# A change to a kernel

A Trainium2 kernel in raw Bass. Each change is traced through the code before it is run; then its result is given, and at the end why.

## The inputs

From the reference program:

~~~python
kernel_name = 'mk_conv_seq_d1_conv_nhwc512_r2_ec8667'
_drawn_inputs = setup_inputs
def setup_inputs(seed: int=0):
    np.random.seed(seed)
    _w = jnp.asarray
    def _rec_inputs():
        import jax
        import jax.numpy as jnp
        _gk = jax.random.key(seed)
        x = -0.000125 + 0.9999 * jax.random.normal(jax.random.fold_in(_gk, 1), (16, 32, 32, 256), jnp.float32)
        return x
    x = _rec_inputs()
    def _L0_conv_setup():
        import jax, jax.numpy as jnp
        import numpy as np
        C = 256
        def _maxpool2x2(x):
            B, H, W, Cc = x.shape
            return x.reshape(B, H // 2, 2, W // 2, 2, Cc).max(axis=(2, 4))
        key = jax.random.key(seed)
        ks = jax.random.split(key, 6)
        x = jax.random.normal(ks[0], (16, 32, 32, C), dtype=jnp.float32)
        s = lambda k, i, o: jax.random.normal(k, (i, o), dtype=jnp.float32) / np.sqrt(i)
        W_theta = s(ks[1], C, C // 8)
        W_phi = s(ks[2], C, C // 8)
        W_g = s(ks[3], C, C // 2)
        W_o = s(ks[4], C // 2, C)
        gamma = jnp.float32(0.7)
        return {'x': x, 'W_theta': W_theta, 'W_phi': W_phi, 'W_g': W_g, 'W_o': W_o, 'gamma': gamma}
    _L0_conv_all = _L0_conv_setup()
    _L0_conv_in = {k: v for k, v in _L0_conv_all.items() if k in ('W_theta', 'W_phi', 'W_g', 'W_o', 'gamma')}
    del _L0_conv_all
    return {'x': x, 'L0_conv_W_theta': _L0_conv_in['W_theta'], 'L0_conv_W_phi': _L0_conv_in['W_phi'], 'L0_conv_W_g': _L0_conv_in['W_g'], 'L0_conv_W_o': _L0_conv_in['W_o'], 'L0_conv_gamma': _L0_conv_in['gamma']}
def setup_inputs(seed=0):
    import zlib
    import numpy as np
    out = dict(_drawn_inputs(seed))
    spreads = {}
    factors = {}
    for name, (base, spread) in spreads.items():
        noise = np.random.default_rng([zlib.crc32(name.encode()), seed]).standard_normal(out[name].shape)
        drawn = base * np.exp(spread * noise) if base else spread * noise
        out[name] = jnp.asarray(drawn.astype(out[name].dtype))
    for name, factor in factors.items():
        out[name] = (out[name] * factor).astype(out[name].dtype)
    return out
~~~

## The kernel

This version passes the check below. Parts that the changes do not touch are left out, as marked.

~~~python
import concourse.bass as bass
from concourse import mybir
from contextlib import ExitStack
B, H, W, C = 16, 32, 32, 256
P = 128
DK = C // 8
DV = C // 2
Q = H * W
NK = Q // 4
WIN = 4
TILES = Q // P
CC = C // P
KC = NK // P
HALF = Q // 2
HT = TILES // 2
# ... lines 16 to 22 stand in the diff
    ALU = mybir.AluOpType
    ACT = mybir.ActivationFunctionType
    AX = mybir.AxisListType
    ctx = ExitStack()
    with ctx:
        def sb(name, shape, dt=f32):
            return ctx.enter_context(nc.sbuf_tensor(name, shape, dt))
        def bank(name):
            return ctx.enter_context(nc.psum_tensor(name, [P, HALF], f32))
        def sem(name):
# ... lines 33 to 45 stand in the diff
        g_hi, g_lo = sb("g_hi", [P, NK], f32r), sb("g_lo", [P, NK], f32r)
        G_hi, G_lo = sb("G_hi", [P, 3, KC, GW], f32r), sb("G_lo", [P, 3, KC, GW], f32r)
        neg_parts = sb("neg_parts", [P, P])
        neg_hi, neg_lo = sb("neg_hi", [TILES, P], f32r), sb("neg_lo", [TILES, P], f32r)
        e_sb = sb("e_sb", [P, 4, HALF])
        e_hi, e_lo = sb("e_hi", [P, 2, 4, HALF], f32r), sb("e_lo", [P, 2, 4, HALF], f32r)
        r_sum = sb("r_sum", [P, TILES])
        proj = [bank("proj0"), bank("proj1")]
        score = [bank("score0"), bank("score1")]
# ... lines 55 to 62 stand in the diff
            return outb[0] if i < 2 else proj[0] if i == LAST else score[0]
        def out_bank(i, t):
            if i == LAST - 2:
                return (outb[0], outb[1], proj[0])[t % 3]
            if i >= LAST - 1:
                return proj[0] if i < LAST and t == 0 else (shift[1], outb[0], outb[1], shift[0])[t % 4]
            return (outb[0], outb[1], proj[0], proj[1], shift[0], outb[0], outb[1], score[1])[t]
        def shift_bank(i, n):
            if i == LAST:
                return (score[0], score[1], proj[1], score[0])[n]
# ... lines 73 to 79 stand in the diff
        fixed_ready, ident_zero, ident_ready = sem("fixed_ready"), sem("ident_zero"), sem("ident_ready")
        w_hi_ready, w_lo_ready = sem("w_hi_ready"), sem("w_lo_ready")
        wog_ready, wo_hi_ready, wo_lo_ready = sem("wog_ready"), sem("wo_hi_ready"), sem("wo_lo_ready")
        x0_hi_ready = [sem(f"x0_hi_ready{c}") for c in range(CC)]
        x0_lo_ready = sem("x0_lo_ready")
# ... lines 85 to 90 stand in the diff
        score_ready, max_ready = sem("score_ready"), sem("max_ready")
        neg_hi_ready, neg_lo_ready = sem("neg_hi_ready"), sem("neg_lo_ready")
        neg_turned = sem("neg_turned")
        shifted_ready, e_ready, e_lo_ready = sem("shifted_ready"), sem("e_ready"), sem("e_lo_ready")
        out_ready, r_ready, y_ready = sem("out_ready"), sem("r_ready"), sem("y_ready")
        block = ctx.enter_context(nc.Block())
# ... lines 97 to 103 stand in the diff
            return theta[THETA + r:THETA + r + 1, i % 3, :].bitcast(f32).rearrange("r (t n) -> r t n", t=TILES)
        def real(i):
            return 0 <= i < B
# ... lines 107 to 119 stand in the diff
            def store(i, h):
                sp.wait_ge(y_ready, TILES * i + HT * h + HT)
                sp.dma_start(out[i, h], y_sb[:, h]).then_inc(y_out[h], 16)
            sp.dma_start(w_sb[:, :, :], w_proj).then_inc(w_in, 16)
# ... lines 124 to 139 stand in the diff
                        load_t(a + 2, h)
                store(d, 0)
# ... lines 142 to 147 stand in the diff
            store(LAST - 2, 0)
            load_n(LAST, 0)
            max_into_stack(LAST)
            store(LAST - 2, 1)
            load_n(LAST, 1)
            store(LAST - 1, 0)
            store(LAST - 1, 1)
            store(LAST, 0)
            sp.wait_ge(y_ready, TILES * LAST + 6)
            sp.dma_start(out[LAST, 1, :, 0:2, :], y_sb[:, 1, 0:2, :]).then_inc(y_out[1], 16)
            sp.wait_ge(y_ready, TILES * LAST + 8)
            sp.dma_start(out[LAST, 1, :, 3:4, :], y_sb[:, 1, 3:4, :]).then_inc(y_out[1], 16)
            sp.wait_ge(y_out[0], 16 * B)
# ... lines 161 to 167 stand in the diff
                        pe.wait_ge(w_hi_ready, 1)
                    elif n == 1:
                        pe.wait_ge(w_lo_ready, 1)
# ... lines 171 to 212 stand in the diff
                        pe.wait_ge(G_lo_ready, i + 1)
                elif n == 1:
                    if i > 0:
                        pe.wait_ge(neg_lo_ready, i)
                    if i > 1 and i < LAST:
                        pe.wait_ge(y_ready, TILES * (i - 2) + TILES)
                else:
                    pe.wait_ge(max_ready, 4 * i + n - 1)
                for k in range(2):
                    t = 2 * n + k
                    last = nc.tensor.matmul(score[n % 2][:, NK * k:NK * (k + 1)],
                                            theta[0:THETA, i % 3, P * t:P * (t + 1)], phi[0:THETA, i % 3, :],
                                            start=(k == 0), stop=True, skip_group_check=True)
                last.then_inc(score_ready, 1)
            def turn_max(i):
                if i == 0:
                    pe.wait_ge(ident_ready, 1)
                    pe.wait_ge(fixed_ready, 4)
                pe.wait_ge(max_ready, 4 * i + 4)
                nc.tensor.transpose(neg_bank[:, 0:P], neg_parts[:, :], ident[:, :]).then_inc(neg_turned, 1)
            def mix(i):
                if i == 0:
                    pe.wait_ge(wo_lo_ready, 1)
                elif i == 1:
                    pe.wait_ge(G_lo_ready, 1)
                elif i == LAST:
                    pe.wait_ge(y_ready, TILES * (i - 1) + 1)
# ... lines 240 to 244 left out
                for k in range(KC):
                    cells = slice(P * k, P * (k + 1))
                    for g, w in ((g_hi, wo_hi), (g_hi, wo_lo), (g_lo, wo_hi)):
                        last = nc.tensor.matmul(mix_bank(i)[:, C * k:C * (k + 1)], g[:, cells], w[:, :],
                                                start=(n == 0), stop=(n % 3 == 2), skip_group_check=True)
                        n += 1
                last.then_inc(G_ready, 1)
            def shifted(i, n):
                h, k = divmod(n, KC)
                if n == 0:
                    pe.wait_ge(neg_in[i % 3], neg_loads(i))
                if i == LAST:
                    if n == 0:
                        pe.wait_ge(max_ready, 4 * i + 3)
                    elif n == 1:
                        pe.wait_ge(neg_lo_ready, i + 1)
                    elif n == 2:
                        pe.wait_ge(g_pooled, 2 * i + 2)
                    else:
                        pe.wait_ge(e_ready, 4 * i + 1)
                elif n >= 2:
                    pe.wait_ge(e_ready, 4 * i + n - 1)
                elif i == LAST - 1:
                    pe.wait_ge(e_ready, 4 * (i - 1) + n + 3)
                elif i > 0:
                    pe.wait_ge(e_ready, 4 * (i - 1) + n + 3)
                    if n == 0:
                        pe.wait_ge(y_ready, TILES * (i - 1) + 4 + 1)
                else:
                    pe.wait_ge(g_pooled, 2 + n + 1)
                nc.tensor.matmul(shift_bank(i, n)[:, :], phi[0:STACK, i % 3, P * k:P * (k + 1)],
                                 theta[0:STACK, i % 3, HALF * h:HALF * (h + 1)],
                                 start=True, stop=True).then_inc(shifted_ready, 1)
            def output(i, t):
                h, w = divmod(t, HT)
                if t == 0:
# ... lines 281 to 287 stand in the diff
                    pe.wait_ge(y_ready, TILES * (i - 1) + 5 + t + 1)
                elif i == LAST - 1:
                    pe.wait_ge(e_ready, 4 * i + t)
                elif t < 2:
                    if i > 0:
                        pe.wait_ge(y_ready, TILES * (i - 1) + 6 + t + 1)
                elif i == LAST - 2 and t == 2:
                    pe.wait_ge(g_pooled, 2 * LAST + 1)
                elif i == LAST - 2:
                    pe.wait_ge(y_ready, TILES * i + t - 3 + 1)
                elif t < 4:
                    pe.wait_ge(g_pooled, 2 * (i + 2) + t - 1)
                elif t == 4:
                    pe.wait_ge(e_ready, 4 * i + 3)
                elif t < 7:
                    pe.wait_ge(y_ready, TILES * i + t - 5 + 1)
                else:
                    pe.wait_ge(neg_lo_ready, i + 2)
                cells = slice(P * w, P * (w + 1))
                n = 0
                for k in range(KC):
                    if w == 0:
                        pe.wait_ge(e_ready, 4 * i + KC * h + k + 1)
                    for e, G in ((e_hi, G_hi), (e_hi, G_lo), (e_lo, G_hi)):
                        if w == 0 and e is e_lo:
                            pe.wait_ge(e_lo_ready, 4 * i + KC * h + k + 1)
                        last = nc.tensor.matmul(out_bank(i, t)[:, 0:GW], e[:, i % 2, KC * h + k, cells], G[:, i % 3, k, :],
                                                start=(n == 0), stop=(n == 3 * KC - 1))
                        n += 1
                last.then_inc(out_ready, 1)
            def outputs(i, ts):
                for t in ts:
                    output(i, t)
# ... lines 321 to 343 stand in the diff
            mix(1)
            shifted(0, 2)
            values(2, 0)
            scores(1, 2)
            shifted(0, 3)
            values(2, 1)
            scores(1, 3)
# ... lines 351 to 363 stand in the diff
                    outputs(d, (3, 4))
                    mix(a)
                    outputs(d, (5, 6))
                    shifted(b, 0)
                    shifted(b, 1)
                    output(d, 7)
            outputs(LAST - 2, (0, 1))
            turn_max(LAST - 1)
            scores(LAST, 0)
            outputs(LAST - 2, (2, 3))
            scores(LAST, 1)
            output(LAST - 2, 4)
            shifted(LAST - 1, 0)
            shifted(LAST - 1, 1)
            output(LAST - 2, 5)
            scores(LAST, 2)
            scores(LAST, 3)
            shifted(LAST - 1, 2)
            outputs(LAST - 2, (6, 7))
            shifted(LAST - 1, 3)
            turn_max(LAST)
            outputs(LAST - 1, (0, 1, 2, 3))
            shifted(LAST, 0)
            shifted(LAST, 1)
            shifted(LAST, 2)
            mix(LAST)
            output(LAST - 1, 4)
            shifted(LAST, 3)
            outputs(LAST - 1, (5, 6, 7))
            outputs(LAST, range(TILES))
# ... lines 394 to 415 stand in the diff
                    act.wait_ge(G_ready, i)
                nc.scalar.copy(g_hi[:, :], g_max[:, :]).then_inc(g_hi_ready, 1)
            def neg_high(i):
                act.wait_ge(neg_turned, i + 1)
                if i > 0:
                    act.wait_ge(neg_in[(i - 1) % 3], neg_loads(i - 1))
                nc.scalar.copy(neg_hi[:, :], neg_bank[0:TILES, 0:P]).then_inc(neg_hi_ready, 1)
                act.wait_ge(neg_hi_ready, i + 1)
                act.dma_start(max_row(i, 0), neg_hi[:, :].bitcast(f32)).then_inc(neg_in[i % 3], 16)
            def G_high(i):
                act.wait_ge(G_ready, i + 1)
                nc.scalar.copy(G_hi[:, i % 3, :, 0:C],
                               mix_bank(i)[:, :].rearrange("p (k c) -> p k c", k=KC)).then_inc(G_hi_ready, 1)
            def exps(i, n):
                h = n // KC
                act.wait_ge(shifted_ready, 4 * i + n + 1)
                if i >= 2:
                    act.wait_ge(out_ready, TILES * (i - 2) + HT * h + HT)
                nc.scalar.activation(e_hi[:, i % 2, n, :], shift_bank(i, n)[:, :], ACT.Exp)
                if i > 0:
                    act.wait_ge(e_lo_ready, 4 * (i - 1) + n + 1)
# ... lines 437 to 462 stand in the diff
            exps(0, 3)
# ... lines 464 to 473 stand in the diff
                    x_high(a + 1, 1)
                elif a < LAST:
                    x_high(a + 1, 0)
                    x_high(a + 1, 1)
                    g_high(a)
                neg_high(b)
                if a < LAST:
                    G_high(a)
                exps(b, 0)
                exps(b, 1)
            exps(LAST - 1, 2)
            neg_high(LAST)
            exps(LAST - 1, 3)
            g_high(LAST)
            exps(LAST, 0)
            exps(LAST, 1)
            G_high(LAST)
            exps(LAST, 2)
            exps(LAST, 3)
            act.wait_ge(y_ready, TILES * LAST + 7)
            act.dma_start(out[LAST, 1, :, 2:3, :], y_sb[:, 1, 2:3, :]).then_inc(y_out[1], 16)
        @block.gpsimd
        def _(pool):
            nc.gpsimd.memset(e_lo[:, 1, 3, :].bitcast(f32), 0.0).then_inc(warm_ready, 1)
            nc.gpsimd.memset(ident[:, :], 0.0).then_inc(ident_zero, 1)
            pool.wait_ge(ident_zero, 1)
            nc.gpsimd.affine_select(out=ident[:, :], in_=ident[:, :], compare_op=ALU.not_equal, fill=1.0,
# ... lines 501 to 507 stand in the diff
                nc.gpsimd.tensor_tensor(e_lo[:, i % 2, n, :], e_sb[:, n, :], e_hi[:, i % 2, n, :].bitcast(f32),
                                        ALU.subtract).then_inc(e_lo_ready, 1)
            def g_low(i):
                pool.wait_ge(g_hi_ready, i + 1)
                nc.gpsimd.tensor_tensor(g_lo[:, :], g_max[:, :], g_hi[:, :].bitcast(f32),
                                        ALU.subtract).then_inc(g_lo_ready, 1)
            pool.wait_ge(wo_in, 16)
            nc.gpsimd.tensor_scalar(w_og[:, :], wo_sb[:, 0:C], wo_sb[:, C:C + 1], None, ALU.mult).then_inc(wog_ready, 1)
            pool.wait_ge(x0_lo_ready, 2 * CC)
            nc.gpsimd.sem_inc(x_lo_ready, 2)
            x_low(1, 0)
            x_low(1, 1)
            pool.wait_ge(wo_hi_ready, 1)
            nc.gpsimd.tensor_tensor(wo_lo[:, :], w_og[:, :], wo_hi[:, :].bitcast(f32),
                                    ALU.subtract).then_inc(wo_lo_ready, 1)
            g_low(0)
            x_low(2, 0)
            x_low(2, 1)
            g_low(1)
            e_low(0, 0)
            e_low(0, 1)
            for s in range(2, B):
                a, b, d = s, s - 1, s - 2
                e_low(d, 2)
                e_low(d, 3)
                if a == 2:
                    g_low(a)
                    x_low(a + 1, 0)
                    x_low(a + 1, 1)
                elif a < LAST:
                    x_low(a + 1, 0)
                    g_low(a)
                    x_low(a + 1, 1)
                e_low(b, 0)
                e_low(b, 1)
            e_low(LAST - 1, 2)
            e_low(LAST - 1, 3)
            g_low(LAST)
            for n in range(4):
                e_low(LAST, n)
# ... lines 548 to 571 stand in the diff
                    dve.wait_ge(g_lo_ready, i)
                v.tensor_reduce(g_max[:, P * h:P * (h + 1)], value_bank(i, h)[:, :].rearrange("p (w n) -> p n w", w=WIN),
                                AX.X, ALU.max).then_inc(g_pooled, 1)
            def maxima(i, n):
                dve.wait_ge(score_ready, 4 * i + n + 1)
                if n == 0 and i > 0:
                    dve.wait_ge(neg_turned, i)
                v.tensor_reduce(neg_parts[:, 2 * n:2 * n + 2], score[n % 2][:, :].rearrange("p (t k) -> p t k", t=2),
                                AX.X, ALU.max, negate=True).then_inc(max_ready, 1)
            def neg_low(i):
                dve.wait_ge(neg_hi_ready, i + 1)
                if i > 0:
                    dve.wait_ge(neg_in[(i - 1) % 3], neg_loads(i - 1))
                v.tensor_tensor(neg_lo[:, :], neg_bank[0:TILES, 0:P], neg_hi[:, :].bitcast(f32),
                                ALU.subtract).then_inc(neg_lo_ready, 1)
            def G_low(i):
                dve.wait_ge(G_hi_ready, i + 1)
                v.tensor_tensor(G_lo[:, i % 3, :, 0:C], mix_bank(i)[:, :].rearrange("p (k c) -> p k c", k=KC),
                                G_hi[:, i % 3, :, 0:C].bitcast(f32), ALU.subtract).then_inc(G_lo_ready, 1)
            def reciprocal(i, t):
                dve.wait_ge(out_ready, TILES * i + t + 1)
                v.reciprocal(r_sum[:, t:t + 1], out_bank(i, t)[:, C:C + 1]).then_inc(r_ready, 1)
            def finish(i, t):
                h, w = divmod(t, HT)
                if w == 0:
                    dve.wait_ge(xn_in[i % 2][h], loads(i))
                    if i > 0:
                        dve.wait_ge(y_out[h], 16 * i)
                dve.wait_ge(r_ready, TILES * i + t + 1)
                v.scalar_tensor_tensor(y_sb[:, h, w, :], out_bank(i, t)[:, 0:C], r_sum[:, t:t + 1],
                                       x_n[:, i % 2, h, w, :], ALU.mult, ALU.add).then_inc(y_ready, 1)
            v.memset(neg_parts[:, :], 0.0).then_inc(fixed_ready, 1)
            v.memset(phi[THETA:STACK, :, :].bitcast(f32), 1.0).then_inc(fixed_ready, 1)
# ... lines 605 to 613 stand in the diff
            for c in (1, 0):
                dve.wait_ge(x0_hi_ready[c], 1)
                v.tensor_tensor(x_lo[:, 0, 0, c, :], x_t[:, 0, 0, c, :], x_hi[:, 0, 0, c, :].bitcast(f32),
                                ALU.subtract).then_inc(x0_lo_ready, 1)
            def finishes(i, ts):
                for t in ts:
                    reciprocal(i, t)
                    finish(i, t)
            dve.wait_ge(x_hi_ready, 1)
# ... lines 623 to 653 stand in the diff
            g_pool(2, 0)
            maxima(1, 2)
            g_pool(2, 1)
            maxima(1, 3)
# ... lines 658 to 669 stand in the diff
                    maxima(b, 3)
                if a < LAST:
                    finishes(d, (0,))
                    neg_low(b)
                    finishes(d, (1, 2, 3, 4, 5))
                    G_low(a)
                    finishes(d, (6, 7))
            finishes(LAST - 2, (0,))
            neg_low(LAST - 1)
            finishes(LAST - 2, (1,))
            maxima(LAST, 0)
            finishes(LAST - 2, (2,))
            maxima(LAST, 1)
            finishes(LAST - 2, (3, 4))
            maxima(LAST, 2)
            maxima(LAST, 3)
            finishes(LAST - 2, (5, 6, 7))
            neg_low(LAST)
            g_pool(LAST, 1)
            finishes(LAST - 1, (0, 1, 2, 3, 4))
            G_low(LAST)
            finishes(LAST - 1, (5, 6, 7))
            finishes(LAST, range(TILES))
_INS = ["x", "L0_conv_W_theta", "L0_conv_W_phi", "L0_conv_W_g", "L0_conv_W_o", "L0_conv_gamma"]
def kernel(**inputs):
    import numpy as _np
    import concourse.bacc as _bacc
    from concourse import mybir as _mybir
    from concourse.bass_utils import run_bass_kernel_spmd as _run
    nc = _bacc.Bacc("TRN2", target_bir_lowering=False, num_devices=1)
    x, w_t, w_p, w_g, w_o, gamma = (_np.asarray(inputs[name]) for name in _INS)
    cells = x.reshape(B, 2, 8, 2, 16, 2, C)
# ... lines 702 to 708 stand in the diff
    for name, a in laid.items():
        arrays[name] = _np.ascontiguousarray(a)
        args.append(nc.dram_tensor(name, a.shape, _mybir.dt.from_np(a.dtype), kind="ExternalInput").ap())
    out = nc.dram_tensor("out", (B, 2, P, HT, C), _mybir.dt.float32, kind="ExternalOutput").ap()
    nonlocal_block(nc, *args, out)
    r = _run(nc, [arrays], core_ids=[0])
    y = r.results[0]["out"].reshape(B, 2, 16, 8, 2, 2, C).transpose(0, 1, 3, 4, 2, 5, 6)
    return y.reshape(B, H, W, C)
~~~

## The check

Each version is built for the chip and then run in the instruction-level simulator with its race detector on. The run must end, and the outputs must be finite and agree with the reference within bounds. A version can fail by a data race, a semaphore race, a deadlock, NaN or inf, wrong values, a read of memory that it has not written, or a refusal by the build. The simulator fills memory that was never written with NaN and refuses most reads of bytes that still belong to an earlier tile.

## Change 1, to the kernel above

~~~diff
--- before.py
+++ after.py
@@ -16,7 +16,8 @@
 THETA = 3 * DK
 STACK = THETA + 2
 GW = C + 2
-PROJ = P + DV
+TP = 2 * DK
+PROJ = TP + DV
 WARM = 8
 def nonlocal_block(nc, xt, xn, w_proj, w_out, out):
     f32, f32r = mybir.dt.float32, mybir.dt.float32r
@@ -33,13 +34,14 @@
             return ctx.enter_context(nc.semaphore(name))
         ident = sb("ident", [P, P])
         w_sb = sb("w_sb", [P, CC, PROJ])
-        w_hi, w_lo = sb("w_hi", [P, CC, PROJ], f32r), sb("w_lo", [P, CC, PROJ], f32r)
+        w_hi, w_lo = sb("w_hi", [P, CC, DV], f32r), sb("w_lo", [P, CC, DV], f32r)
         wo_sb, w_og = sb("wo_sb", [P, C + 1]), sb("w_og", [P, C])
         wo_hi, wo_lo = sb("wo_hi", [P, C], f32r), sb("wo_lo", [P, C], f32r)
-        x_t = sb("x_t", [P, 2, 2, CC, HALF])
+        x_t = sb("x_t", [P, 3, 2, CC, HALF])
         x_hi, x_lo = sb("x_hi", [P, 2, 2, CC, HALF], f32r), sb("x_lo", [P, 2, 2, CC, HALF], f32r)
         x_n = sb("x_n", [P, 2, 2, HT, C])
         y_sb = sb("y_sb", [P, 2, HT, C])
+        theta_hi, theta_lo = sb("theta_hi", [P, HALF], f32r), sb("theta_lo", [P, HALF], f32r)
         theta = sb("theta", [P, 3, Q], f32r)
         phi = sb("phi", [P, 3, NK], f32r)
         g_max = sb("g_max", [P, NK])
@@ -55,8 +57,10 @@
         shift = [bank("shift0"), bank("shift1")]
         outb = [bank("out0"), bank("out1")]
         neg_bank = score[1]
-        phi_max = outb[1][THETA:P, 0:NK]
+        phi_max = outb[1][:, 0:P]
         LAST = B - 1
+        def tp_bank(i):
+            return proj[0] if i == 1 else proj[1]
         def value_bank(i, h):
             return shift[h] if i < 2 else proj[h]
         def mix_bank(i):
@@ -73,7 +77,7 @@
             return shift[n % 2]
         w_in, wo_in, warm_ready = sem("w_in"), sem("wo_in"), sem("warm_ready")
         x0_in = sem("x0_in")
-        xt_in = [[sem(f"xt_in{s}{h}") for h in range(2)] for s in range(2)]
+        xt_in = [[sem(f"xt_in{s}{h}") for h in range(2)] for s in range(3)]
         xn_in = [[sem(f"xn_in{s}{h}") for h in range(2)] for s in range(2)]
         neg_in = [sem(f"neg_in{s}") for s in range(3)]
         y_out = [sem(f"y_out{h}") for h in range(2)]
@@ -85,6 +89,7 @@
         x_hi_ready, x_lo_ready = sem("x_hi_ready"), sem("x_lo_ready")
         tp_ready, g_ready = sem("tp_ready"), sem("g_ready")
         theta_hi_ready, theta_lo_ready = sem("theta_hi_ready"), sem("theta_lo_ready")
+        theta_in, phi_in = sem("theta_in"), [sem(f"phi_in{s}") for s in range(2)]
         phi_pooled, phi_hi_ready, phi_lo_ready = sem("phi_pooled"), sem("phi_hi_ready"), sem("phi_lo_ready")
         g_pooled, g_hi_ready, g_lo_ready = sem("g_pooled"), sem("g_hi_ready"), sem("g_lo_ready")
         G_ready, G_hi_ready, G_lo_ready = sem("G_ready"), sem("G_hi_ready"), sem("G_lo_ready")
@@ -97,7 +102,9 @@
         def loads(i):
             return 16 * (i // 2 + 1)
         def loads_t(i, h):
-            return loads(i) - 16 if i % 2 == 0 and h == 0 else loads(i)
+            return 16 * (i // 3) if i % 3 == 0 and h == 0 else 16 * (i // 3 + 1)
+        def theta_loads(i):
+            return 6 * 16 * (i + 1)
         def neg_loads(i):
             return 32 * (i // 3 + 1)
         def max_row(i, r):
@@ -107,13 +114,29 @@
         @block.sync
         def _(sp):
             def load_t(i, h):
-                if i >= 2:
-                    sp.wait_ge(x_lo_ready, 2 * (i - 2) + h + 1)
-                sp.dma_start(x_t[:, i % 2, h], xt[i, h]).then_inc(xt_in[i % 2][h], 16)
+                if i >= 3:
+                    sp.wait_ge(tp_ready, i - 2)
+                    sp.wait_ge(x_lo_ready, 2 * (i - 3) + h + 1)
+                sp.dma_start(x_t[:, i % 3, h], xt[i, h]).then_inc(xt_in[i % 3][h], 16)
             def load_n(i, h):
                 if i >= 2:
                     sp.wait_ge(y_ready, TILES * (i - 2) + HT * h + HT)
                 sp.dma_start(x_n[:, i % 2, h], xn[i, h]).then_inc(xn_in[i % 2][h], 16)
+            def theta_into_stack(i):
+                sp.wait_ge(theta_hi_ready, i + 1)
+                for h in range(2):
+                    rows, pixels = slice(TP * h, TP * h + DK), slice(HALF * h, HALF * (h + 1))
+                    for r in (0, 2 * DK):
+                        sp.dma_start(theta[r:r + DK, i % 3, pixels].bitcast(f32),
+                                     theta_hi[rows, :].bitcast(f32)).then_inc(theta_in, 16)
+                sp.wait_ge(phi_hi_ready, 2 * i + 2)
+                sp.dma_start(phi[DK:2 * DK, i % 3, :].bitcast(f32),
+                             phi[0:DK, i % 3, :].bitcast(f32)).then_inc(phi_in[i % 2], 16)
+                sp.wait_ge(theta_lo_ready, i + 1)
+                for h in range(2):
+                    rows, pixels = slice(TP * h, TP * h + DK), slice(HALF * h, HALF * (h + 1))
+                    sp.dma_start(theta[DK:2 * DK, i % 3, pixels].bitcast(f32),
+                                 theta_lo[rows, :].bitcast(f32)).then_inc(theta_in, 16)
             def max_into_stack(i):
                 sp.wait_ge(neg_lo_ready, i + 1)
                 sp.dma_start(max_row(i, 1), neg_lo[:, :].bitcast(f32)).then_inc(neg_in[i % 3], 16)
@@ -124,16 +147,20 @@
             sp.dma_start(x_t[:, 0, 0], xt[0, 0]).then_inc(x0_in, 16)
             load_t(0, 1)
             sp.dma_start(wo_sb[:, :], w_out).then_inc(wo_in, 16)
-            for i in (1, 2):
-                for h in range(2):
-                    load_t(i, h)
+            for h in range(2):
+                load_t(1, h)
+            theta_into_stack(0)
+            for h in range(2):
+                load_t(2, h)
             for h in range(2):
                 load_n(0, h)
+            theta_into_stack(1)
             for h in range(2):
                 load_t(3, h)
             max_into_stack(0)
             for s in range(2, LAST):
                 a, b, d = s, s - 1, s - 2
+                theta_into_stack(a)
                 max_into_stack(b)
                 for h in range(2):
                     if a + 2 < B:
@@ -142,6 +169,7 @@
                 for h in range(2):
                     load_n(b, h)
                 store(d, 1)
+            theta_into_stack(LAST)
             max_into_stack(LAST - 1)
             for h in range(2):
                 load_n(LAST - 1, h)
@@ -161,7 +189,25 @@
             sp.wait_ge(y_out[1], 16 * (B + 2))
         @block.tensor
         def _(pe):
-            def first_project():
+            def theta_phi(i):
+                if i == 0:
+                    pe.wait_ge(w_in, 16)
+                    pe.wait_ge(x0_in, 16)
+                    pe.wait_ge(xt_in[0][1], 16)
+                else:
+                    for h in range(2):
+                        pe.wait_ge(xt_in[i % 3][h], loads_t(i, h))
+                if i == 2:
+                    pe.wait_ge(theta_lo_ready, 1)
+                    pe.wait_ge(phi_pooled, 1)
+                elif i > 2:
+                    pe.wait_ge(y_ready, TILES * (i - 3) + 4)
+                for c in range(CC):
+                    for h in range(2):
+                        last = nc.tensor.matmul(tp_bank(i)[TP * h:TP * (h + 1), :], w_sb[:, c, 0:TP],
+                                                x_t[:, i % 3, h, c, :], start=(c == 0), stop=(c == CC - 1))
+                last.then_inc(tp_ready, 1)
+            def first_values():
                 for n, c in ((0, 0), (1, 0), (0, 1), (1, 1), (2, 1), (2, 0)):
                     if n == 0:
                         pe.wait_ge(x0_hi_ready[c], 1)
@@ -171,42 +217,34 @@
                     else:
                         pe.wait_ge(x0_lo_ready, 2 - c)
                     w, x = ((w_hi, x_hi), (w_lo, x_hi), (w_hi, x_lo))[n]
-                    last = nc.tensor.matmul(proj[0][:, :], w[:, c, 0:P], x[:, 0, 0, c, :],
+                    last = nc.tensor.matmul(value_bank(0, 0)[:, :], w[:, c, :], x[:, 0, 0, c, :],
                                             start=(n == 0 and c == 0), stop=(n == 2 and c == 0))
-                last.then_inc(tp_ready, 1)
-            def project(i, h, cols, bank_, done):
-                for c in range(CC):
-                    for n, w in enumerate((w_hi, w_lo)):
-                        nc.tensor.matmul(bank_[:, :], w[:, c, cols:cols + P], x_hi[:, i % 2, h, c, :],
-                                         start=(c == 0 and n == 0), stop=False)
-                for c in range(CC):
-                    if i == 0 and h == 1 and cols == 0:
-                        pe.wait_ge(x0_lo_ready, CC + 1 + c)
-                    elif i > 0 and cols == 0:
-                        pe.wait_ge(x_lo_ready, 2 * i + h + 1)
-                    last = nc.tensor.matmul(bank_[:, :], w_hi[:, c, cols:cols + P], x_lo[:, i % 2, h, c, :],
-                                            start=False, stop=(c == CC - 1))
-                last.then_inc(done, 1)
-            def theta_phi(i, h):
-                if i in (1, 2):
-                    pe.wait_ge(theta_lo_ready, 2 * (i - 1) + h + 1)
-                    pe.wait_ge(phi_pooled, 2 * (i - 1) + h + 1)
-                elif i > 2:
-                    pe.wait_ge(y_ready, TILES * (i - 3) + 2 + h + 1)
-                pe.wait_ge(x_hi_ready, 2 * i + h)
-                project(i, h, 0, proj[h], tp_ready)
+                last.then_inc(g_ready, 1)
             def values(i, h):
                 if i == 1:
                     pe.wait_ge(g_pooled, h + 1)
                 elif i > 1:
-                    pe.wait_ge(theta_lo_ready, 2 * i + h + 1)
-                    pe.wait_ge(phi_pooled, 2 * i + h + 1)
-                project(i, h, P, value_bank(i, h), g_ready)
+                    pe.wait_ge(theta_lo_ready, i + h)
+                    pe.wait_ge(phi_pooled, i + h)
+                pe.wait_ge(x_hi_ready, 2 * i + h)
+                for c in range(CC):
+                    for n, w in enumerate((w_hi, w_lo)):
+                        nc.tensor.matmul(value_bank(i, h)[:, :], w[:, c, :], x_hi[:, i % 2, h, c, :],
+                                         start=(c == 0 and n == 0), stop=False)
+                for c in range(CC):
+                    if i == 0:
+                        pe.wait_ge(x0_lo_ready, CC + 1 + c)
+                    elif c == 0:
+                        pe.wait_ge(x_lo_ready, 2 * i + h + 1)
+                    last = nc.tensor.matmul(value_bank(i, h)[:, :], w_hi[:, c, :], x_lo[:, i % 2, h, c, :],
+                                            start=False, stop=(c == CC - 1))
+                last.then_inc(g_ready, 1)
             def scores(i, n):
                 if n == 0:
-                    pe.wait_ge(theta_lo_ready, 2 * i + 2)
+                    pe.wait_ge(theta_in, theta_loads(i))
+                    pe.wait_ge(phi_in[i % 2], loads(i))
                     pe.wait_ge(phi_hi_ready, 2 * i + 2)
-                    pe.wait_ge(phi_lo_ready, i + 1)
+                    pe.wait_ge(phi_lo_ready, 2 * i + 2)
                     if i == 1 or i == LAST:
                         pe.wait_ge(max_ready, 4 * (i - 1) + 3)
                     elif i > 1:
@@ -281,7 +319,7 @@
                     pe.wait_ge(G_lo_ready, max(i + 1, 2))
                 if t == 1 and real(i + 2):
                     pe.wait_ge(phi_hi_ready, 2 * (i + 2) + 2)
-                    pe.wait_ge(phi_lo_ready, i + 3)
+                    pe.wait_ge(phi_lo_ready, 2 * (i + 2) + 2)
                 if i == LAST or (i == LAST - 1 and t > 4):
                     pe.wait_ge(y_ready, TILES * i + t - 4 + 1)
                 elif i == LAST - 1 and t < 3:
@@ -321,23 +359,20 @@
             pe.wait_ge(warm_ready, 1)
             for n in range(WARM):
                 nc.tensor.matmul(score[0][:, :], e_lo[:, 1, 3, 0:P], e_lo[:, 1, 3, :], start=True, stop=True)
-            first_project()
-            values(0, 0)
-            theta_phi(0, 1)
+            first_values()
+            theta_phi(0)
             values(0, 1)
-            theta_phi(1, 0)
+            theta_phi(1)
+            values(1, 0)
             scores(0, 0)
             scores(0, 1)
-            values(1, 0)
+            values(1, 1)
             scores(0, 2)
             scores(0, 3)
-            theta_phi(1, 1)
             turn_max(0)
-            values(1, 1)
             mix(0)
-            theta_phi(2, 0)
             scores(1, 0)
-            theta_phi(2, 1)
+            theta_phi(2)
             shifted(0, 0)
             shifted(0, 1)
             scores(1, 1)
@@ -351,13 +386,15 @@
             for s in range(2, B):
                 a, b, d = s, s - 1, s - 2
                 if s > 2:
-                    for h in range(2):
-                        theta_phi(a, h)
-                        scores(b, h)
-                        shifted(d, 2 + h)
-                    for h in range(2):
-                        values(a, h)
-                        scores(b, 2 + h)
+                    scores(b, 0)
+                    theta_phi(a)
+                    shifted(d, 2)
+                    values(a, 0)
+                    scores(b, 1)
+                    shifted(d, 3)
+                    values(a, 1)
+                    scores(b, 2)
+                    scores(b, 3)
                 if a < LAST:
                     outputs(d, (0, 1, 2))
                     turn_max(b)
@@ -394,22 +431,23 @@
         @block.scalar
         def _(act):
             def x_high(i, h):
-                act.wait_ge(xt_in[i % 2][h], loads_t(i, h))
+                act.wait_ge(xt_in[i % 3][h], loads_t(i, h))
                 if i >= 2:
                     act.wait_ge(g_ready, 2 * (i - 2) + h + 1)
-                nc.scalar.copy(x_hi[:, i % 2, h], x_t[:, i % 2, h]).then_inc(x_hi_ready, 1)
+                nc.scalar.copy(x_hi[:, i % 2, h], x_t[:, i % 3, h]).then_inc(x_hi_ready, 1)
             def first_x_high(c):
                 act.wait_ge(x0_in, 16)
                 nc.scalar.copy(x_hi[:, 0, 0, c, :], x_t[:, 0, 0, c, :]).then_inc(x0_hi_ready[c], 1)
-            def theta_high(i, h):
-                act.wait_ge(tp_ready, 2 * i + h + 1)
-                nc.scalar.copy(theta[0:THETA, i % 3, HALF * h:HALF * (h + 1)],
-                               proj[h][0:THETA, :]).then_inc(theta_hi_ready, 1)
+            def theta_high(i):
+                act.wait_ge(tp_ready, i + 1)
+                if i > 0:
+                    act.wait_ge(theta_in, theta_loads(i - 1))
+                nc.scalar.copy(theta_hi[:, :], tp_bank(i)[:, :]).then_inc(theta_hi_ready, 1)
             def phi_high(i):
-                act.wait_ge(phi_pooled, 2 * i + 2)
-                nc.scalar.copy(phi[0:DK, i % 3, :], phi_max).then_inc(phi_hi_ready, 1)
-                act.wait_ge(phi_hi_ready, 2 * i + 1)
-                nc.scalar.copy(phi[DK:2 * DK, i % 3, :], phi[0:DK, i % 3, :].bitcast(f32)).then_inc(phi_hi_ready, 1)
+                act.wait_ge(phi_pooled, i + 1)
+                for h in range(2):
+                    nc.scalar.copy(phi[0:DK, i % 3, P * h:P * (h + 1)],
+                                   phi_max[TP * h + DK:TP * (h + 1), :]).then_inc(phi_hi_ready, 1)
             def g_high(i):
                 act.wait_ge(g_pooled, 2 * i + 2)
                 if i > 0:
@@ -437,26 +475,23 @@
                 nc.scalar.activation(e_sb[:, n, :], shift_bank(i, n)[:, :], ACT.Exp).then_inc(e_ready, 1)
             first_x_high(0)
             x_high(0, 1)
-            theta_high(0, 0)
             x_high(1, 0)
-            theta_high(0, 1)
+            theta_high(0)
+            phi_high(0)
             x_high(1, 1)
-            phi_high(0)
-            theta_high(1, 0)
+            theta_high(1)
             act.wait_ge(wog_ready, 1)
             nc.scalar.copy(wo_hi[:, :], w_og[:, :]).then_inc(wo_hi_ready, 1)
+            phi_high(1)
             x_high(2, 0)
             x_high(2, 1)
             g_high(0)
-            theta_high(1, 1)
             neg_high(0)
-            phi_high(1)
             G_high(0)
             g_high(1)
-            theta_high(2, 0)
+            theta_high(2)
             exps(0, 0)
             exps(0, 1)
-            theta_high(2, 1)
             G_high(1)
             phi_high(2)
             exps(0, 2)
@@ -464,10 +499,10 @@
             for s in range(2, B):
                 a, b, d = s, s - 1, s - 2
                 if s > 2:
-                    for h in range(2):
-                        theta_high(a, h)
-                        exps(d, 2 + h)
+                    theta_high(a)
+                    exps(d, 2)
                     phi_high(a)
+                    exps(d, 3)
                 if a == 2:
                     x_high(a + 1, 0)
                     g_high(a)
@@ -501,7 +536,7 @@
                                     base=0, pattern=[[-1, P]], channel_multiplier=1).then_inc(ident_ready, 1)
             def x_low(i, h):
                 pool.wait_ge(x_hi_ready, 2 * i + h)
-                nc.gpsimd.tensor_tensor(x_lo[:, i % 2, h], x_t[:, i % 2, h], x_hi[:, i % 2, h].bitcast(f32),
+                nc.gpsimd.tensor_tensor(x_lo[:, i % 2, h], x_t[:, i % 3, h], x_hi[:, i % 2, h].bitcast(f32),
                                         ALU.subtract).then_inc(x_lo_ready, 1)
             def e_low(i, n):
                 pool.wait_ge(e_ready, 4 * i + n + 1)
@@ -548,24 +583,24 @@
         @block.vector
         def _(dve):
             v = nc.vector
-            def phi_pool(i, h):
-                dve.wait_ge(tp_ready, 2 * i + h + 1)
-                if h == 0 and i >= 3:
+            def phi_pool(i):
+                dve.wait_ge(theta_hi_ready, i + 1)
+                if i >= 3:
                     dve.wait_ge(y_ready, TILES * (i - 3) + TILES)
-                elif h == 0 and i > 0:
+                elif i > 0:
                     dve.wait_ge(phi_hi_ready, 2 * i)
-                    dve.wait_ge(phi_lo_ready, i)
-                v.tensor_reduce(phi_max[:, P * h:P * (h + 1)], proj[h][THETA:P, :].rearrange("p (w n) -> p n w", w=WIN),
+                    dve.wait_ge(phi_lo_ready, 2 * i)
+                v.tensor_reduce(phi_max, tp_bank(i)[:, :].rearrange("p (w n) -> p n w", w=WIN),
                                 AX.X, ALU.max).then_inc(phi_pooled, 1)
-            def theta_low(i, h):
-                rows, pixels = slice(DK, 2 * DK), slice(HALF * h, HALF * (h + 1))
-                dve.wait_ge(theta_hi_ready, 2 * i + h + 1)
-                v.tensor_tensor(theta[rows, i % 3, pixels], proj[h][rows, :], theta[rows, i % 3, pixels].bitcast(f32),
+            def theta_low(i):
+                v.tensor_tensor(theta_lo[:, :], tp_bank(i)[:, :], theta_hi[:, :].bitcast(f32),
                                 ALU.subtract).then_inc(theta_lo_ready, 1)
             def phi_low(i):
-                dve.wait_ge(phi_hi_ready, 2 * i + 1)
-                v.tensor_tensor(phi[2 * DK:THETA, i % 3, :], phi_max, phi[0:DK, i % 3, :].bitcast(f32),
-                                ALU.subtract).then_inc(phi_lo_ready, 1)
+                for h in range(2):
+                    dve.wait_ge(phi_hi_ready, 2 * i + h + 1)
+                    cells = slice(P * h, P * (h + 1))
+                    v.tensor_tensor(phi[2 * DK:THETA, i % 3, cells], phi_max[TP * h + DK:TP * (h + 1), :],
+                                    phi[0:DK, i % 3, cells].bitcast(f32), ALU.subtract).then_inc(phi_lo_ready, 1)
             def g_pool(i, h):
                 dve.wait_ge(g_ready, 2 * i + h + 1)
                 if i > 0:
@@ -605,9 +640,9 @@
             v.memset(G_hi[:, :, :, C:GW].bitcast(f32), 1.0).then_inc(fixed_ready, 1)
             v.memset(G_lo[:, :, :, C:GW].bitcast(f32), 0.0).then_inc(fixed_ready, 1)
             dve.wait_ge(w_in, 16)
-            v.tensor_copy(w_hi[:, :, :], w_sb[:, :, :]).then_inc(w_hi_ready, 1)
+            v.tensor_copy(w_hi[:, :, :], w_sb[:, :, TP:PROJ]).then_inc(w_hi_ready, 1)
             dve.wait_ge(w_hi_ready, 1)
-            v.tensor_tensor(w_lo[:, :, :], w_sb[:, :, :], w_hi[:, :, :].bitcast(f32),
+            v.tensor_tensor(w_lo[:, :, :], w_sb[:, :, TP:PROJ], w_hi[:, :, :].bitcast(f32),
                             ALU.subtract).then_inc(w_lo_ready, 1)
             dve.wait_ge(x0_in, 16)
             v.tensor_copy(x_hi[:, 0, 0, 1, :], x_t[:, 0, 0, 1, :]).then_inc(x0_hi_ready[1], 1)
@@ -623,31 +658,25 @@
             for c in range(CC):
                 v.tensor_tensor(x_lo[:, 0, 1, c, :], x_t[:, 0, 1, c, :], x_hi[:, 0, 1, c, :].bitcast(f32),
                                 ALU.subtract).then_inc(x0_lo_ready, 1)
-            phi_pool(0, 0)
-            theta_low(0, 0)
-            phi_pool(0, 1)
-            theta_low(0, 1)
+            g_pool(0, 0)
+            phi_pool(0)
+            theta_low(0)
             phi_low(0)
-            g_pool(0, 0)
+            g_pool(0, 1)
+            phi_pool(1)
+            theta_low(1)
+            phi_low(1)
             maxima(0, 0)
+            g_pool(1, 0)
             maxima(0, 1)
-            g_pool(0, 1)
             maxima(0, 2)
             maxima(0, 3)
-            phi_pool(1, 0)
-            theta_low(1, 0)
+            g_pool(1, 1)
             neg_low(0)
-            phi_pool(1, 1)
-            theta_low(1, 1)
-            phi_low(1)
-            g_pool(1, 0)
-            g_pool(1, 1)
             G_low(0)
-            phi_pool(2, 0)
-            theta_low(2, 0)
             maxima(1, 0)
-            phi_pool(2, 1)
-            theta_low(2, 1)
+            phi_pool(2)
+            theta_low(2)
             maxima(1, 1)
             G_low(1)
             phi_low(2)
@@ -658,12 +687,12 @@
             for s in range(2, B):
                 a, b, d = s, s - 1, s - 2
                 if s > 2:
-                    for h in range(2):
-                        phi_pool(a, h)
-                        theta_low(a, h)
-                        maxima(b, h)
+                    maxima(b, 0)
+                    phi_pool(a)
+                    theta_low(a)
+                    maxima(b, 1)
+                    g_pool(a, 0)
                     phi_low(a)
-                    g_pool(a, 0)
                     maxima(b, 2)
                     if a < LAST:
                         g_pool(a, 1)
@@ -702,7 +731,7 @@
     laid = {
         "in_xt": cells.transpose(0, 1, 6, 3, 5, 4, 2).reshape(B, 2, CC, P, HALF).transpose(0, 1, 3, 2, 4),
         "in_xn": cells.transpose(0, 1, 4, 2, 3, 5, 6).reshape(B, 2, P, HT, C),
-        "in_w_proj": _np.concatenate([w_t, w_t, w_t, w_p, w_g], axis=1).reshape(CC, P, PROJ).transpose(1, 0, 2),
+        "in_w_proj": _np.concatenate([w_t, w_p, w_g], axis=1).reshape(CC, P, PROJ).transpose(1, 0, 2),
         "in_w_out": _np.concatenate([w_o, _np.broadcast_to(_np.reshape(gamma, (1, 1)), (P, 1))], axis=1),
     }
     arrays, args = {}, []
~~~

### Trace

1. Hunks in order.
 - Constants: `TP = 64`, `PROJ = 192`.
 - SBUF: `w_hi/w_lo` shrink to `DV` columns, `x_t` has 3 slots, `theta_hi/theta_lo` [128, 512] are new.
 - PSUM: `phi_max = outb[1][:, 0:P]`; `tp_bank(i)` is `proj[0]` for i = 1, else `proj[1]`.
 - Semaphores: `xt_in` for 3 slots, `theta_in`, `phi_in[2]`; `loads_t` changes and `theta_loads` is new.
 - SP: `load_t` guards change, `theta_into_stack` is new, the start-up order changes.
 - PE: `theta_phi` is one fp32 product per image, `first_values` replaces `first_project`, `project` is inlined into `values`, waits and order change.
 - ACT, Pool, DVE: `theta_high`, `phi_high`, `phi_pool`, `theta_low`, `phi_low` and `x_t` indices change, with new order.
 - Host: weights become `[w_t, w_p, w_g]`.

2. Shapes. Host width is 32+32+128 = 192 = `PROJ`. Output rows of `tp_bank` are theta 0:32, phi 32:64 for h=0, and theta 64:96, phi 96:128 for h=1. `phi_max[TP*h+DK:TP*(h+1)]` gives 32:64 and 96:128, the phi rows. `theta_hi[TP*h:TP*h+DK]` gives 0:32 and 64:96, the theta rows. `phi_pool` reduces [128, 4×128] over w into [128, 128]. The pooled theta rows are never read. The stack is theta hi/lo/hi against phi hi/hi/lo, so the three products are the same as before.

3. Space in bytes per partition. Weights and identity take 8196, `x_t` 24576, `x_hi/x_lo` 32768, `x_n` 16384, `y_sb` 8192, the new theta pair 4096, theta and phi 15360. The g, G, neg, e and `r_sum` buffers take 57984. The sum is 167556, well under about 208 KiB.

4. Does the new matmul break a PSUM rule? Four matmuls run (c0h0 start, c0h1 start, c1h0 stop, c1h1 stop) in one bank, with two groups open. The Trainium skill states that `first_mm` clears only the quadrants written, and that groups in different quadrants of one bank are independent. Partitions 0:64 and 64:128 are quadrants 0-1 and 2-3. Both use K=128, so these are different column tiles, not row tiles. Output is 512 fp32, one bank. Operands are both fp32 with N=512. `skip_group_check` is not passed; by quadrant neither group overlaps the other.

5. `tp_bank` reuse. `theta_phi(0)` finds `proj[1]` unused and `theta_phi(1)` finds `proj[0]` unused, since `first_values` went to `shift[0]`. `theta_phi(2)` waits `theta_lo_ready` 1 and `phi_pooled` 1. That covers the ACT copy too, as `phi_pool` waits `theta_hi_ready`. For i=3, `y_ready` ≥ 4 covers outputs (0,2) in `proj[0]` and (0,3) in `proj[1]`; those outputs waited `g_pooled` 5 and 6, image 2's pooling. `values(3,0)` follows on PE, so `proj[0]` is free. `values(3,1)` in `proj[1]` waits `theta_lo_ready` 4 and `phi_pooled` 4. For i=15, `y_ready` ≥ 100 does the same for image 12.

6. Removed waits in `values`: for `values(2,0)` the old count 2i+h+1 becomes i+h = 2, which is image 1, the user of `proj[0]`. For h=1 it is 3, image 2, the user of `proj[1]`. `x_hi_ready` 2i+h now stands in `values`: (0,1) needs 1, (1,0) needs 2, matching the ACT order. Weights were awaited in `first_values`.

7. `phi_max` bank. `phi_pool(i)` writes all of `outb[1]`'s partitions. For i ≥ 3 it waits for all eight finishes of image i-3, which include t=1 and t=6. Image i-3's t=1 had waited both phi counts of image i-1, so the last readers are done. `output(i-2,1)` waits `phi_hi_ready` and `phi_lo_ready` at 2i+2. For i = 1 and 2 the waits are 2 and 4, two per image, matching the two increments.

8. Can ACT and DVE collide in `outb[1]`? `phi_low` h=0 may read partitions 32:64 while `phi_high` h=1 reads 96:128. Those are different quadrants, and the Trainium skill reports such accesses clean. On the same half, DVE waits for ACT's increment.

9. `theta_into_stack`. It adds four hi and two lo transfers, 96 per image, equal to `theta_loads`. `theta_high(i)` waits for the full 96·i before rewriting, so no later increment can fill an earlier wait. `theta_lo` is rewritten after `phi_pool(i)`'s wait on `theta_hi_ready`, itself after that total. `phi_in[i%2]`: image 2's transfer follows `phi_high(2)`, which follows `theta_phi(2)` on PE, after `scores(0,0)` awaited 16; in the loop `scores(a-2,0)` precedes `theta_phi(a)` likewise.

10. Slot i%3 of `theta` and `phi`. Transfers for image 3 need `theta_hi_ready` 4, hence `theta_phi(3)`, hence `y_ready` ≥ 4. `shifted(0,3)` precedes `output(0,0)` on PE, and matmuls complete in program order, so the old rows are finished with. The phi rows wait further, for y 8. The float32 bitcasts on both sides avoid a cast on the SP queue.

11. `x_t`. `load_t(3,h)` waits `tp_ready` 1 and `x_lo_ready` h+1; the Pool's `sem_inc(x_lo_ready, 2)` follows `x0_lo_ready` 4. So the PE, ACT and DVE readers of slot 0 are done. `loads_t`: image 3 is 16 for h=0 (image 0 used `x0_in`) and 32 for h=1.

12. Start-up by hand for a cycle. SP reaches `theta_into_stack(0)` after `load_t(1)`. It needs `theta_hi` 1, `phi_hi` 2, `theta_lo` 1. ACT gives these after `x_high(1,0)`, whose load is already issued. DVE's `g_pool(0,0)` needs only `first_values`. ACT `theta_high(1)` then has 96, and `phi_high(1)` meets `phi_pool(1)`. DVE `g_pool(1,0)` may need `g_lo` 1: ACT reaches `g_high(0)` after `load_t(2)`, and Pool follows. PE reaches `scores(0,1)` after `values(1,0)`, which needs only `g_pooled` 1. `scores(1,0)` needs theta total 192, and SP reaches that after `load_n(0)`, which has no wait. `shifted(0,0)` needs `max_into_stack(0)`, after `load_t(3)`, which is already satisfied.

13. Trip s=3. `scores(2,0)` uses `theta_into_stack(2)`, which SP issued before `max_into_stack(1)`. `theta_phi(3)` feeds `theta_high(3)`; then `shifted(1,2)`, `exps(1,2)`, `phi_high(3)`. DVE takes `maxima(2,0)`, `phi_pool(3)`, `theta_low(3)`, `maxima(2,1)`, `g_pool(3,0)`, `phi_low(3)`. `scores(2,1)` follows `values(3,0)`, which waits only counts of 3, so no cycle appears. At s=15 `theta_into_stack(15)` precedes `max_into_stack(14)`, whose `neg_low(14)` follows `finishes(13,(0,))`; that output's t=0 needs nothing from SP's later work. Output (13,1) waits 32 for both phi counts, which are reached.

14. Operands. `theta_low` and `phi_low` each have one PSUM and one SBUF input, so no quadrant mismatch between SBUF inputs arises. Starts are 0, 32, 64, 96. GpSimd touches no PSUM.

15. Weighing. No fault was found. The riskiest new access is the pair of open groups in one bank, closed by the output slice `tp_bank(i)[TP * h:TP * (h + 1), :]` lying in separate quadrants; next is the theta transfer reuse, closed by `act.wait_ge(theta_in, theta_loads(i - 1))`. A builder check stricter than quadrants remains the only unseen danger. A pass is forecast.

Verdict before the run: it passes the check (chance of passing: 83 in 100).

### Result

The version passed the check. It also gave the right result on a Trainium2 chip.

## Why change 1 passed

A near version failed with a data race:

~~~text
PsumBankConflict: PSUM bank conflict (core 0): Activation READ(proj1) and the earlier DVE READ(proj1) both use PSUM bank 1, partitions 0-31, and nothing orders them: the earlier instruction is DVE instruction #13 and engine Activation is only synchronized with DVE instructions through #9.
Prior Instruction I-3485 : DVE TensorReduce wait:S[tp_ready]>=1 out=[dt.float32@out1_set:[[512, 128], [1, 128]]] in=[dt.float32@proj1_set:[[512, 128], [1, 128], [128, 4]]] op=AluOpType.max axis=AxisListType.X  update:S[phi_pooled]++1
[cut]
~~~

From that version to this one:

~~~diff
--- before.py
+++ after.py
@@ -372,6 +372,6 @@
             turn_max(0)
             mix(0)
+            scores(1, 0)
             theta_phi(2)
-            scores(1, 0)
             shifted(0, 0)
             shifted(0, 1)
@@ -387,11 +387,13 @@
                 a, b, d = s, s - 1, s - 2
                 if s > 2:
+                    scores(b, 0)
                     theta_phi(a)
-                    for h in range(2):
-                        scores(b, h)
-                        shifted(d, 2 + h)
-                        values(a, h)
-                    for h in range(2):
-                        scores(b, 2 + h)
+                    shifted(d, 2)
+                    values(a, 0)
+                    scores(b, 1)
+                    shifted(d, 3)
+                    values(a, 1)
+                    scores(b, 2)
+                    scores(b, 3)
                 if a < LAST:
                     outputs(d, (0, 1, 2))
@@ -583,5 +585,5 @@
             v = nc.vector
             def phi_pool(i):
-                dve.wait_ge(tp_ready, i + 1)
+                dve.wait_ge(theta_hi_ready, i + 1)
                 if i >= 3:
                     dve.wait_ge(y_ready, TILES * (i - 3) + TILES)
@@ -592,5 +594,4 @@
                                 AX.X, ALU.max).then_inc(phi_pooled, 1)
             def theta_low(i):
-                dve.wait_ge(theta_hi_ready, i + 1)
                 v.tensor_tensor(theta_lo[:, :], tp_bank(i)[:, :], theta_hi[:, :].bitcast(f32),
                                 ALU.subtract).then_inc(theta_lo_ready, 1)
@@ -674,7 +675,7 @@
             neg_low(0)
             G_low(0)
+            maxima(1, 0)
             phi_pool(2)
             theta_low(2)
-            maxima(1, 0)
             maxima(1, 1)
             G_low(1)
@@ -687,9 +688,9 @@
                 a, b, d = s, s - 1, s - 2
                 if s > 2:
+                    maxima(b, 0)
                     phi_pool(a)
                     theta_low(a)
-                    maxima(b, 0)
+                    maxima(b, 1)
                     g_pool(a, 0)
-                    maxima(b, 1)
                     phi_low(a)
                     maxima(b, 2)
~~~

The tightest place is the bank that `theta_phi(i)` fills. Two engines read it: ACT in `nc.scalar.copy(theta_hi[:, :], tp_bank(i)[:, :])` and DVE in `phi_pool`. Both read all 128 partitions.

In the near version `phi_pool` opened with `dve.wait_ge(tp_ready, i + 1)` and did not wait for the ACT copy; that wait is on the same increment that releases the ACT copy, so the two reads could overlap. The message names this pair: an ACT read of `proj1` against a DVE TensorReduce waiting `S[tp_ready]>=1`, on partitions 0-31.

Here `phi_pool` opens with `dve.wait_ge(theta_hi_ready, i + 1)`, and that increment sits on the ACT copy itself. DVE reads only after ACT has finished. `theta_low`, which lost its own wait, follows `phi_pool` on the same queue and inherits it.

The deciding rule is the Trainium skill's: two engines on one PSUM bank and quadrant collide, reads against reads included. The message applies the same rule. The other hunks of that diff only reorder `scores` against `theta_phi`, and `maxima` against `phi_pool`, `theta_low` and `g_pool`; the message does not involve them.

The two open matmul groups in one bank also hold, because `tp_bank(i)[TP * h:TP * (h + 1), :]` puts them in different quadrants.

The trace in hindsight. The deciding fact, that `phi_pool` waits `theta_hi_ready`, appears in steps 5 and 9, but only as support for bank and buffer reuse. Step 8 asked about an ACT and DVE collision in `outb[1]` alone; the same question for `proj[0]` and for `proj[1]`, the bank in the near version's message, was never put.

Step 7 is right in "For i = 1 and 2 the waits are 2 and 4, two per image": the code has `dve.wait_ge(phi_hi_ready, 2 * i)`, which is indeed 2 and 4, so the count stands. The byte sum 167556 recounts. Steps 12 and 13 are false in small points. In step 12 ACT does not give `theta_lo`: `theta_lo_ready` is raised by DVE's `theta_low`. `values(1,0)` does not need only `g_pooled` 1: it also waits `x_hi_ready` 2 and `x_lo_ready` 3. In step 13 `values(3,0)` does not wait only counts of 3: it also waits `x_hi_ready` 6 and `x_lo_ready` 7. The run ended, so none of these waits closes a cycle.

The result settles the doubt in step 15 about a builder check on the two groups. `output`, `shift_bank` and `out_bank`, on which steps 5 and 7 lean, are printed in full between the kernel and the diff; only lines 240 to 244, inside `mix`, are left out.

To carry over. When a change lets ACT and VectorE both read one PSUM bank after a matmul, check that one reader waits on the other's completion, not only on the matmul's semaphore, since two reads of one bank and quadrant collide too.
